# A change to a kernel

A Trainium2 kernel in Tile for eight cores. Each change is traced through the code before it is run; then its result is given, and at the end why.

## The inputs

From the reference program:

~~~python
kernel_name = 'mk_conv_preact_d2_conv_nhwc256_836ebb'
~~~

The reference program's inputs, by name, type and shape, before any split over the cores:

~~~text
x: bfloat16 [1, 128, 256, 256]
L0_conv_nonbatched_bias: bfloat16 [1, 8, 256, 256]
L0_conv_Wq: bfloat16 [256, 256]
L0_conv_Wk: bfloat16 [256, 256]
L0_conv_Wv: bfloat16 [256, 256]
L0_conv_Wg: bfloat16 [256, 256]
L0_conv_gating_bias: bfloat16 [256]
L0_conv_Wo: bfloat16 [256, 256]
L0_conv_bo: bfloat16 [256]
L1_conv_mask: bfloat16 [1, 128, 256]
L1_conv_nonbatched_bias: bfloat16 [1, 8, 256, 256]
L1_conv_w_qkv: bfloat16 [768, 256]
L1_conv_w_gate: bfloat16 [256, 256]
L1_conv_gating_bias: bfloat16 [256]
L1_conv_w_o: bfloat16 [256, 256]
L1_conv_b_o: bfloat16 [256]
~~~

## The kernel

This version passes the check below. Parts that the changes do not touch are left out, as marked.

~~~python
import numpy as np
import concourse.libnrt as ln
from concourse import mybir
from concourse.kernels.custom_comms.operand import get_peer_info
BF = mybir.dt.bfloat16
F32 = mybir.dt.float32
AF = mybir.ActivationFunctionType
OP = mybir.AluOpType
AX = mybir.AxisListType
GROUPS = [list(range(8))]
SCALE = 32.0 ** -0.5
NROW = 16
NPAIR = 8
NU = 4 * NPAIR
REC_MAX = 2.0**8
REC_MIN = 2.0**-60
BIAS_SQ_MAX = 1600.0
LOGICAL = {a.logical: a for a in (ln.ArmIdentity(k, n=128) for k in range(128))}
def input_shard_spec():
    return {
        "x": (None, ("core_a", "core_b", "hbm"), None, None),
        "L1_conv_mask": (None, ("core_a", "core_b", "hbm"), None),
    }
def col(ap_1d, tile_, nc, eng):
    eng.dma_start(out=tile_, in_=ap_1d.rearrange("(k p) -> p k", p=128))
def kernel(tc, ins, outs):
# ... lines 27 to 33 left out
    ident = cp.tile([128, 128], BF, name="ident")
    grp = cp.tile([128, 128], F32, name="grp")
    ones_bf = cp.tile([128, 1], BF, name="ones_bf")
# ... lines 37 to 40 left out
    ones_r = cp.tile([1, 128], BF, name="ones_r")
    nc.gpsimd.memset(ones_r[:], 1.0)
    ones_f = cp.tile([128, 128], F32, name="ones_f")
    nc.gpsimd.memset(ones_f[:], 1.0)
    x1T = cp.tile([128, 2, NROW * 256], BF, name="x1T")
    expB1 = cp.tile([128, 8, 2, 256], BF, name="expB1")
    W1 = cp.tile([128, 5, 2, 256], BF, name="W1")
    em = cp.tile([128, 2, NROW], F32, name="em")
    bo_b = cp.tile([128, 256], BF, name="bo_b")
    vecs = cp.tile([128, 3, 2], BF, name="vecs")
    gbh = cp.tile([128, 2, 2], F32, name="gbh")
    rec0 = cp.tile([128, NROW * 2, 2, 4], F32, name="rec0")
    rec1 = cp.tile([128, NROW * 2, 2, 4], F32, name="rec1")
    st1 = cp.tile([128, 2, 2, NPAIR + 1], F32, name="st1")
    bmax = cp.tile([128, 4], F32, name="bmax")
    nrm = cp.tile([128, 2, 4], F32, name="nrm")
    l0_cm = tc.sbuf_pool(name="l0", bufs=1)
    lp = l0_cm.__enter__()
    xT = lp.tile([128, 2, NROW * 256], BF, name="xT")
    expB0 = lp.tile([128, 8, 2, 256], BF, name="expB0")
    W0 = lp.tile([128, 5, 2, 256], BF, name="W0")
    st_cm = tc.sbuf_pool(name="st", bufs=1)
    sp = st_cm.__enter__()
    x_nat = sp.tile([128, NROW, 2, 256], BF, name="x_nat")
    wn = sp.tile([128, 2, 5, 2, 256], BF, name="wn")
    bn = sp.tile([128, 2, 8, 2, 256], BF, name="bn")
    mk = sp.tile([NROW, 256], BF, name="mk")
    mke = sp.tile([NROW, 256], BF, name="mke")
    sst = sp.tile([128, 4], F32, name="sst")
    scr = sp.tile([128, 128], F32, name="scr")
# ... lines 71 to 83 left out
    def load_w(l, js=range(5)):
        return [nc.sync.dma_start(out=wn[:, l, j], in_=wsrc[l][j].rearrange("(b p) c -> p b c", p=128)) for j in js]
    def load_b(l, hs=((0, 4), (4, 8))):
        return [
            nc.sync.dma_start(out=bn[:, l, a:b], in_=bsrc[l][0, a:b].rearrange("h (p t) k -> p h t k", t=2)) for a, b in hs
        ]
    load_w(0, (0, 1))
    load_b(0, ((0, 4), (4, 6)))
    bo0 = cp.tile([128, 2], F32, name="bo0")
    psS_cm = tc.psum_pool(name="psS", bufs=2)
    psS = psS_cm.__enter__()
# ... lines 95 to 100 left out
    zero = sp.tile([128, 512], BF, name="zero")
    nc.vector.memset(zero[:], 0.0)
    def warm_pe(n=1):
        warm = psV.tile([128, 512], F32, name="pv")
        for w in range(n):
            nc.tensor.matmul(warm[:], zero[:, 0:128], zero[:], start=True, stop=True)
    warm_pe(8)
    gram2 = psS.tile([128, 2, 2, 256], F32, name="S")
    sums2 = psS.tile([128, 2, 2, 256], F32, name="S")
    gram = [gram2[:, b].rearrange("p a b -> p (a b)") for b in range(2)]
    sums = [sums2[:, b].rearrange("p a b -> p (a b)") for b in range(2)]
    def ppt():
        return psP.tile([128, 512], F32, name="pp")
    def evac(eng, dst, src, scale=None):
        if eng == 0:
            nc.vector.tensor_copy(dst, src) if scale is None else nc.vector.tensor_scalar(dst, src, scale, None, OP.mult)
        else:
            nc.scalar.activation(dst, src, AF.Copy, scale=1.0 if scale is None else scale)
    def x_transposes(p, eng, bank=None):
        tv = (ppt()[:] if bank is None else bank).bitcast(BF).rearrange("p (b c) -> p b c", b=2)
        for b in range(2):
            for i in range(4):
                nc.tensor.transpose(tv[:, b, i * 128 : i * 128 + 128], x_nat[:, 2 * p + i // 2, i % 2, b * 128 : b * 128 + 128], ident[:])
        fin = lambda: evac(eng, xT[:, :, p * 512 : p * 512 + 512], tv)
        return fin() if bank is None else fin
    def prep_w(l, W, j, eng):
        n = min(2, 5 - j)
        tv = ppt()[:].bitcast(BF).rearrange("p (j k e) -> p j k e", j=2, k=2)
        for jj in range(n):
            for k in range(2):
                for b in range(2):
                    nc.tensor.transpose(tv[:, jj, k, b * 128 : b * 128 + 128], wn[:, l, j + jj, b, k * 128 : k * 128 + 128], ident[:])
        evac(eng, W[:, j : j + n], tv[:, 0:n], scale=0.5 if j == 4 else None)
    def prep_b(l, E, h, bank=None):
        tv = (ppt()[:] if bank is None else bank).bitcast(BF).rearrange("p (h k q) -> p h k q", h=2, k=2)
        for hh in range(2):
            for kt in range(2):
                for qt in range(2):
                    nc.tensor.transpose(tv[:, hh, kt, qt * 128 : qt * 128 + 128], bn[:, l, h + hh, qt, kt::2], ident[:])
        fin = lambda: nc.scalar.activation(E[:, h : h + 2], tv, AF.Exp)
        return fin() if bank is None else fin
    bsq = {}
    marks = {}
    def bias_sq(l, hb, after):
        b2 = sp.tile([128, 1024], BF, name=f"b2_{l}{hb}")
        v = bn[:, l, 2 * hb : 2 * hb + 2].rearrange("p h t k -> p (h t k)")
        sq = nc.gpsimd.tensor_tensor(b2[:], v, v, OP.mult)
        if after is not None:
            tc.add_manual_dep(
                sq.ins, after.ins.name, mybir.DependencyInfo(mybir.DependencyClass.Sync, mybir.DependencyReason.DATA), reason="fill the gap"
            )
        bsq[(l, hb)] = b2
    def bias_sq_end(part):
        pt = ppt()
        hbs = (0, 1, 2, 3) if part == 0 else (0, 1, 3)
        for n, hb in enumerate(hbs):
            for c in range(8):
                nc.tensor.matmul(
                    pt[:, n * 8 + c : n * 8 + c + 1], bsq[(part, hb)][:, c * 128 : c * 128 + 128], ones_bf[:], start=True, stop=True
                )
        return lambda: nc.vector.tensor_reduce(bmax[:, part : part + 1], pt[:, 0 : 8 * len(hbs)], AX.X, OP.max)
    def bias_sq_act(l, hb):
        junk = sp.tile([128, 1024], BF, name="b2_act")
        v = bn[:, l, 2 * hb : 2 * hb + 2].rearrange("p h t k -> p (h t k)")
        nc.scalar.activation(junk[:], v, AF.Square, scale=40.0 / 70.0, accum_out=bmax[:, hb : hb + 1])
# ... lines 166 to 173 left out
    late = load_w(0, (2, 3)) + load_b(0, ((6, 8),)) + load_w(0, (4,))
# ... lines 175 to 177 left out
    late.append(nc.sync.dma_start(out=bo_b[:], in_=ins["L1_conv_b_o"][:].unsqueeze(0).to_broadcast([128, 256])))
    late.append(nc.sync.dma_start(out=mk[:], in_=ins["L1_conv_mask"][0]))
    late += load_w(1) + load_b(1)
    for d in late:
        tc.add_manual_dep(
            d.ins, pay_last.ins.name, mybir.DependencyInfo(mybir.DependencyClass.Sync, mybir.DependencyReason.DATA), reason="load order"
        )
    def gather(l, payload):
        allst = cp.tile([128, 8, 4], F32, name=f"allst{l}")
        with tc.collective(replica_groups=GROUPS, shared_outs=[allst[:]], sems=1) as cc:
            cc.remote_dma_broadcast_einops(allst[:], payload, remote_sem=cc.sems[0], repeat="R p f -> S p R f")
            cc.wait_inc(cc.sems[0], 16, acquire=[allst[:]])
        return allst
    def stats(l, allst):
        tot = wk.tile([128, 4], F32, name="tot")
        nc.vector.tensor_reduce(tot[:], allst[:].rearrange("p r f -> p f r"), AX.X, OP.add)
        pt = ppt()
        nc.tensor.matmul(pt[:, 0:4], grp[:], tot[:], start=True, stop=True)
        mv = cp.tile([128, 2], F32, name=f"mv{l}")
        nc.vector.tensor_copy(mv[:], pt[:, 0:2])
        mvs[l] = mv
        var = wk.tile([128, 2], F32, name="var")
        nc.vector.scalar_tensor_tensor(var[:], mv[:], -1.0, mv[:], OP.mult, OP.mult)
        nc.vector.scalar_tensor_tensor(var[:], pt[:, 2:4], 1e-5, var[:], OP.add, OP.add)
        marks["pow"] = nc.gpsimd.tensor_tensor(nrm[:, l, 0:2], var[:], half[:], OP.pow)
    mvs = {}
    half = cp.tile([128, 2], F32, name="half")
    nc.gpsimd.memset(half[:], -0.5)
    allst0 = gather(0, sst[:])
    prep_w(0, W0, 0, 1)
    x_transposes(0, 0)
    spare = [psS.tile([128, 2, 2, 256], F32, name="S")[:].rearrange("p a b c -> p a (b c)") for _ in range(2)]
# ... lines 210 to 216 left out
    evs = [prep_b(0, expB0, 4, spare[1][:, 0]), x_transposes(2, 1, psV.tile([128, 512], F32, name="pv")[:])]
    for f in evs:
        f()
    def vec_prep():
        nc.vector.tensor_scalar(gbh[:, 0], vecs[:, 0], 0.5, None, OP.mult)
        nc.vector.tensor_scalar(gbh[:, 1], vecs[:, 2], 0.5, None, OP.mult)
        nc.vector.tensor_copy(bo0[:], vecs[:, 1])
    def mask_exp():
        m1 = sp.tile([NROW, 256], F32, name="m1")
        nc.vector.tensor_scalar(m1[:], mk[:], -1.0, 1e9, OP.add, OP.mult)
        nc.scalar.activation(mke[:], m1[:], AF.Exp)
    def mask_prep():
        t = ppt()[:].bitcast(BF)
        for kt in range(2):
            nc.tensor.transpose(t[:, kt * 16 : kt * 16 + 16], mke[:, kt::2], ident[0:16, 0:16])
        return lambda: nc.vector.tensor_copy(em[:].rearrange("p k r -> p (k r)"), t[:, 0:32])
    def make_layer(l, src, W, E, rec, finish_pair, extra, tail):
        st = {}
        def get(p):
            return st.setdefault(p, {})
        def xn(p):
            d = get(p)
            d["xn"] = wk.tile([128, 2, 512], BF, name="xn")
            if p == 0:
                for c in (slice(0, 512),):
                    for k in range(2):
                        nc.vector.tensor_scalar(
                            d["xn"][:, k, c], src[:, k, c], mvs[l][:, k : k + 1], nrm[:, l, k : k + 1], OP.subtract, OP.mult
                        )
                nc.vector.scalar_tensor_tensor(nrm[:, l, 2:4], mvs[l][:], -1.0, nrm[:, l, 0:2], OP.mult, OP.mult)
                return
            for k in range(2):
                eng = nc.vector if l == 1 and k == 1 else nc.gpsimd
                marks["xn"] = eng.tensor_scalar(
                    d["xn"][:, k], src[:, k, 512 * p : 512 * p + 512], nrm[:, l, k : k + 1], nrm[:, l, 2 + k : 3 + k], OP.mult, OP.add
                )
        def proj_T(p, j, name, b, c0=0, n=512, eng=0):
            d = get(p)
            if name not in d:
                d[name] = wk.tile([128, 2, 512], BF, name=name)
            t = ppt()
            for k in range(2):
                nc.tensor.matmul(
                    t[:, 0:n], W[:, j, k, b * 128 : b * 128 + 128], d["xn"][:, k, c0 : c0 + n], start=(k == 0), stop=(k == 1)
                )
            dst = d[name][:, b, c0 : c0 + n]
            if j == 3:
                nc.scalar.activation(dst, t[:, 0:n], AF.Tanh, bias=gbh[:, l, b : b + 1], scale=0.5)
            else:
                evac(eng, dst, t[:, 0:n])
        def proj_V(p, half):
            d = get(p)
            if half == 0:
                d["v"] = wk.tile([128, 4, 8, 33], BF, name="v")
                if l == 0:
                    nc.gpsimd.memset(d["v"][:, :, :, 32:33], 1.0)
                else:
                    for r in range(2):
                        nc.vector.tensor_copy(
                            d["v"][:, 2 * r : 2 * r + 2, :, 32], em[:, :, 2 * p + r].unsqueeze(2).to_broadcast([128, 2, 8])
                        )
            t = ppt()
            for tt in range(2):
                for k in range(2):
                    c0 = half * 256 + tt * 128
                    nc.tensor.matmul(t[:, tt * 256 : tt * 256 + 256], d["xn"][:, k, c0 : c0 + 128], W[:, 2, k], start=(k == 0), stop=(k == 1))
            if l == 0:
                evac(
                    1 if half == 0 and p else 0,
                    d["v"][:, 2 * half : 2 * half + 2, :, 0:32],
                    t[:].rearrange("p (t h c) -> p t h c", t=2, h=8),
                )
            else:
                for tt in range(2):
                    dst = d["v"][:, 2 * half + tt, :, 0:32]
                    tv = t[:, tt * 256 : tt * 256 + 256].rearrange("p (h c) -> p h c", h=8)
                    e = em[:, tt, 2 * p + half : 2 * p + half + 1]
                    if half == 0 and p:
                        nc.scalar.activation(dst, tv, AF.Copy, scale=e)
                    else:
                        nc.vector.tensor_scalar(dst, tv, e, None, OP.mult)
        def qk(s):
            p, i = divmod(s, 4)
            row, hg = divmod(i, 2)
            d = get(p)
            S = [psS.tile([128, 2, 2, 256], F32, name="S") for _ in range(2)]
            for kt in range(2):
                for h4 in range(4):
                    a = 32 * h4
                    nc.tensor.matmul(
                        S[h4 // 2][:, h4 % 2, kt],
                        d["k"][a : a + 32, hg, row * 256 + kt * 128 : row * 256 + kt * 128 + 128],
                        d["q"][a : a + 32, hg, row * 256 : row * 256 + 256],
                        start=True,
                        stop=True,
                        tile_position=(a, 0),
                    )
            for half in range(2):
                P = wk.tile([128, 2, 2, 256], BF, name="P", bufs=4)
                nc.scalar.activation(P[:], S[half][:], AF.Exp, scale=SCALE)
                d[("P", i, half)] = P
        def mult_split(s):
            p, i = divmod(s, 4)
            d = get(p)
            P = d.pop(("P", i, 0))
            PB = wk.tile([128, 2, 2, 256], BF, name="PB", bufs=7)
            h0 = (i % 2) * 4
            for h, eng in enumerate((nc.gpsimd, nc.vector)):
                m = eng.tensor_tensor(
                    PB[:, h].rearrange("p b c -> p (b c)"),
                    P[:, h].rearrange("p b c -> p (b c)"),
# ... lines 328 to 333 left out
        def mult(s, half):
            p, i = divmod(s, 4)
            hg = i % 2
            d = get(p)
            P = d.pop(("P", i, half))
            PB = wk.tile([128, 2, 2, 256], BF, name="PB", bufs=7)
            h0 = hg * 4 + half * 2
            eng = nc.gpsimd if half == 0 and 1 <= s else nc.vector
            marks["mult"] = eng.tensor_tensor(
                PB[:].rearrange("p a b c -> p (a b c)"),
                P[:].rearrange("p a b c -> p (a b c)"),
                E[:, h0 : h0 + 2].rearrange("p a b c -> p (a b c)"),
                OP.mult,
            )
            if eng is nc.gpsimd:
                marks["pool_mult"] = marks["mult"]
            d[("PB", i, half)] = PB
        def pv(s, between=None):
            p, i = divmod(s, 4)
            row, hg = divmod(i, 2)
            d = get(p)
            d["pv"] = psV.tile([128, 512], F32, name="pv")[:, 0:264].rearrange("p (t h c) -> p t h c", t=2, h=4)
            for h4 in range(4):
                PB = d[("PB", i, h4 // 2)]
                for qt in range(2):
                    for kt in range(2):
                        nc.tensor.matmul(
                            d["pv"][:, qt, h4],
                            PB[:, h4 % 2, kt, qt * 128 : qt * 128 + 128],
                            d["v"][:, 2 * row + kt, hg * 4 + h4],
                            start=(kt == 0),
                            stop=(kt == 1),
                        )
            rc = rec[:, (2 * p + row) * 2 + hg]
            nc.vector.reciprocal(rc, d["pv"][:, :, :, 32])
            if between:
                between()
            if hg == 0:
                d["w"] = wk.tile([128, 2, 256], BF, name="w")
            nc.vector.tensor_tensor(
                d["w"][:, :, hg * 128 : hg * 128 + 128].rearrange("p t (h c) -> p t h c", h=4),
                d["pv"][:, :, :, 0:32],
                rc.unsqueeze(3).to_broadcast([128, 2, 4, 32]),
                OP.mult,
            )
            if hg == 1:
                d[("w", row)] = d["w"]
        def g1(p):
            d = get(p)
            d["g1"] = wk.tile([128, 2, 512], BF, name="g1")
            nc.vector.tensor_scalar(d["g1"][:], d["g"][:], 1.0, None, OP.add)
        def gate(p, row):
            d = get(p)
            w = d.pop(("w", row))
            wT = ppt()[:].bitcast(BF)[:, 0:512].rearrange("p (b q) -> p b q", b=2)
            for b in range(2):
                for qt in range(2):
                    nc.tensor.transpose(wT[:, b, qt * 128 : qt * 128 + 128], w[:, qt, b * 128 : b * 128 + 128], ident[:])
            if row == 0:
                d["gT"] = wk.tile([128, 2, 512], BF, name="gT")
            nc.vector.tensor_tensor(
                d["gT"][:, :, row * 256 : row * 256 + 256], wT, d["g1"][:, :, row * 256 : row * 256 + 256], OP.mult
            )
        fill = {}
        def build():
            def at(s, f):
                fill.setdefault(s, []).append(f)
            for p in range(NPAIR):
                b = 4 * p
                last = p == NPAIR - 1
                at(b - 3 if p else -1, lambda p=p: xn(p))
                if p == 0:
                    for n, name in enumerate(("q", "k")):
                        for blk, c0, when in ((0, 0, -1), (1, 0, 0), (0, 256, 1), (1, 256, 2)):
                            eng = 0
                            at(when, lambda n=n, name=name, blk=blk, c0=c0, eng=eng: proj_T(0, n, name, blk, c0, 256, eng))
                else:
                    at(b - 2, lambda p=p: proj_T(p, 0, "q", 0))
                    at(b - 2, lambda p=p: proj_T(p, 1, "k", 0, eng=1 if p == 1 else l))
                    at(b - 1, lambda p=p: proj_T(p, 0, "q", 1))
                    at(b - 1, lambda p=p: proj_T(p, 1, "k", 1, eng=int(p == 1 and l == 0)))
                at(b if p else 1, lambda p=p: proj_V(p, 0))
                at(b + 1 if p else 2, lambda p=p: proj_V(p, 1))
                at(b + 1 if p else 2, lambda p=p: proj_T(p, 3, "g", 0))
                at(b + (2 if last else 3), lambda p=p: proj_T(p, 3, "g", 1))
                if not (last and l == 1):
                    at(b + (3 if last else 4), lambda p=p: g1(p))
            for p in range(NPAIR):
                b = 4 * p
                last = p == NPAIR - 1
                fin = finish_pair(p, get)
                if not last:
                    at(b + 4, lambda p=p: gate(p, 0))
                    at(b + 6, lambda p=p: gate(p, 1))
                for k, f in fin:
                    at(k, f)
            for k, f in extra:
                at(k, f)
        def run(lo=-9, hi=999):
            if not fill:
                build()
            for s in range(max(lo, int(min(fill))), min(hi, NU - 1)):
                if s >= 0:
                    qk(s)
                late = 3 <= s <= NU - 4
                if s >= 1 and not late:
                    mult(s - 1, 1)
                for f in fill.get(s - 0.25, []) + fill.get(s, []):
                    f()
                if s >= 0:
                    mult(s, 0)
                for f in fill.get(s + 0.5, []):
                    f()
                if s >= 2:
                    pv(s - 2, (lambda: mult(s - 1, 1)) if late else None)
            if hi < NU:
                return
            assert max(fill) <= NU + 2
            tail(qk, mult, mult_split, pv, gate, g1, get, fill)
        return run
    def fin0(p, get):
        def piece(b, c0, n, idx):
            d = get(p)
            t = ppt()
            for k in range(2):
                nc.tensor.matmul(
                    t[:, 0:n], W0[:, 4, k, b * 128 : b * 128 + 128], d["gT"][:, k, c0 : c0 + n], start=(k == 0), stop=(k == 1)
                )
            dst = slice(512 * p + c0, 512 * p + c0 + n)
            nc.vector.scalar_tensor_tensor(
                x1T[:, b, dst], t[:, 0:n], bo0[:, b : b + 1], xT[:, b, dst], OP.add, OP.add, accum_out=st1[:, 0, b, idx : idx + 1]
            )
        def square(b, c0, n, idx, eng=1):
            sq = lp.tile([128, 512], BF, name=f"sq{eng}")
            src = x1T[:, b, 512 * p + c0 : 512 * p + c0 + n]
            acc = st1[:, 1, b, idx : idx + 1]
            if eng:
                nc.scalar.activation(sq[:, 0:n], src, AF.Square, accum_out=acc)
            else:
                nc.vector.scalar_tensor_tensor(sq[:, 0:n], src, 1.0, src, OP.mult, OP.mult, accum_out=acc)
        b0 = 4 * p
        if p < NPAIR - 1:
            late = p == NPAIR - 2
            return [
                (b0 + (7 if late else 8), lambda: piece(0, 0, 512, p)),
                (b0 + (8 if late else 9), lambda: piece(1, 0, 512, p)),
                (b0 + (8 if late else 10), lambda: square(0, 0, 512, p)),
                (b0 + (9 if late else 12), lambda: square(1, 0, 512, p)),
            ]
        res = []
        for row in range(2):
            for b in range(2):
                res.append((NU + 1 + row, lambda b=b, row=row: piece(b, 256 * row, 256, p + row)))
            if row == 1:
                res.append((NU + 2, lambda: bias_sq_act(1, 2)))
            for b in range(2):
                res.append((NU + 1 + row, lambda b=b, row=row: square(b, 256 * row, 256, p + row, eng=0 if row and b else 1)))
        return res
    extra0 = [
        (0, lambda: prep_w(0, W0, 2, 0)),
        (0, lambda: prep_b(0, expB0, 6)),
        (0, vec_prep),
        (2, lambda: prep_w(0, W0, 4, 1)),
    ]
    extra0 += [(k, lambda i=i: x_transposes(3 + i, 0)) for i, k in enumerate((5, 9, 13, 17, 21))]
    def tail0(qk, mult, mult_split, pv, gate, g1, get, fill):
        last = NU - 1
        def go(k):
            for f in fill.get(k, []):
                f()
        qk(last)
        mult(last - 1, 1)
        pv(last - 2)
        go(last)
        mult_split(last)
        pv(last - 1)
        prep_w(1, W1, 0, 1)
        fill_s = psS.tile([128, 2, 2, 256], F32, name="S")[:, 0].rearrange("p a b -> p (a b)")
        def keep(n):
            for _ in range(n):
                nc.tensor.matmul(fill_s, W0[:, 4, 0, 0:128], W0[:, 0:2, 0], start=True, stop=True)
        keep(3)
        mult(last, 1)
        gate(NPAIR - 1, 0)
        go(last + 1)
        pv(last)
        go(last + 2)
        keep(3)
        gate(NPAIR - 1, 1)
        go(last + 3)
    make_layer(0, xT, W0, expB0, rec0, fin0, extra0, tail0)()
    for l, hb in ((0, 2), (0, 3), (1, 0)):
        bias_sq(l, hb, marks["pool_mult"])
    pay1 = wk.tile([128, 4], F32, name="pay1")
    nc.vector.tensor_reduce(pay1[:], st1[:].rearrange("p a b c -> p (a b) c"), AX.X, OP.add)
    allst1 = gather(1, pay1[:])
    prep_w(1, W1, 2, 0)
    prep_b(1, expB1, 0)
    prep_w(1, W1, 4, 1)
    mask_exp()
    warm_pe(4)
    stats(1, allst1)
    for hb in (1, 3):
        bias_sq(1, hb, marks["pow"])
    spare = psS.tile([128, 2, 2, 256], F32, name="S")[:].rearrange("p a b c -> p a (b c)")
    prep_b(1, expB1, 2)
    evs = [prep_b(1, expB1, 4, spare[:, 0]), prep_b(1, expB1, 6, spare[:, 1])]
    for f in evs:
        f()
    late1 = [
        (-1, lambda: warm_pe(2)),
        (-1, lambda: mask_prep()()),
        (0, lambda: bias_sq_end(0)()),
        (1, lambda: warm_pe(1)),
        (3, lambda: bias_sq_end(1)()),
    ]
    oks = cp.tile([128, 3], F32, name="oks")
    def check(n, rec, a, b):
        rf = rec[:, a:b].rearrange("p a b c -> p (a b c)")
        okc = wk.tile([128, 256], F32, name="okc", bufs=1)
        oc = okc[:, 0 : (b - a) * 8]
        nc.vector.tensor_scalar(oc, rf, REC_MAX, None, OP.is_le)
        nc.vector.scalar_tensor_tensor(oc, rf, REC_MIN, oc, OP.is_ge, OP.mult, accum_out=oks[:, n : n + 1])
    def early_checks():
        check(1, rec1, 0, 24)
        bok = wk.tile([128, 2], F32, name="bok")
        nc.vector.tensor_reduce(bok[:, 0:1], bmax[:, 0:3], AX.X, OP.max)
        nc.vector.tensor_scalar(bok[:, 1:2], bok[:, 0:1], BIAS_SQ_MAX, None, OP.is_le)
        nc.vector.tensor_tensor(oks[:, 0:1], oks[:, 0:1], bok[:, 1:2], OP.mult)
    late1 += [(4, lambda: check(0, rec0, 0, 32)), (26, early_checks)]
    sender = []
    send_flag = []
    tail_o = []
    flag_in = cp.tile([128, 1], F32, name="flag_in")
    flag_all = cp.tile([128, 8, 1], F32, name="flag_all")
    ov = out[0, :, :, :].rearrange("(g r) (p t) c -> p g r t c", r=NROW, t=2)
    chunks = [(2 * i, 0, 2) for i in range(NPAIR - 3)] + [(NROW - 6 + i, 0, 1) for i in range(2)]
    chunks += [(NROW - 4 + r, t, 0) for r in range(4) for t in range(2)]
    FREE = 8
    def fin_piece(p, get, r):
        d = get(p)
        if r == 0:
            d["o"] = wk.tile([128, 1024], BF, name="o", bufs=2)
        t = ppt()
        for tt in range(2):
            c0 = r * 256 + tt * 128
            dst = t[:, tt * 256 : tt * 256 + 256]
            for k in range(2):
                nc.tensor.matmul(dst, d["gT"][:, k, c0 : c0 + 128], W1[:, 4, k], start=(k == 0), stop=False, skip_group_check=True)
            for k in range(2):
                nc.tensor.matmul(
                    dst[:, k * 128 : k * 128 + 128],
                    x1T[:, k, 512 * p + c0 : 512 * p + c0 + 128],
                    ident[:],
                    start=False,
                    stop=(k == 1),
                    skip_group_check=True,
                )
        nc.vector.tensor_tensor(
            d["o"][:, r * 512 : r * 512 + 512].rearrange("p (t c) -> p t c", t=2),
            t[:].rearrange("p (t c) -> p t c", t=2),
            bo_b[:].unsqueeze(1).to_broadcast([128, 2, 256]),
            OP.add,
        )
    def fin1(p, get):
        def piece(r):
            fin_piece(p, get, r)
        b0 = 4 * p
        if p < NPAIR - 3:
            return [
                (b0 + 5, lambda: piece(0)),
                (b0 + 8, lambda: piece(1)),
                (b0 + 9.5, lambda: sender[0](p, get(p)["o"][:])),
            ]
        if p == NPAIR - 1:
            return []
        if p == NPAIR - 3:
            return [
                (b0 + 5, lambda: piece(0)),
                (b0 + 6.5, lambda: sender[0](p, get(p)["o"][:, 0:512])),
                (b0 + 6.75, lambda: piece(1)),
                (b0 + 8, lambda: sender[0](p + 1, get(p)["o"][:, 512:1024])),
            ]
        return [
            (b0 + 5, lambda: piece(0)),
            (b0 + 6, lambda: sender[0](p + 1, get(p)["o"][:, 0:256])),
            (b0 + 6, lambda: sender[0](p + 2, get(p)["o"][:, 256:512])),
        ]
    def out_pre(p, r, t):
        nc.tensor.matmul(
            t.rearrange("p (t c) -> p t c", t=2),
            ones_r[:],
            bo_b[0:1, :].unsqueeze(1).to_broadcast([1, 2, 256]),
            start=True,
            stop=False,
            skip_group_check=True,
        )
        for tt in range(2):
            c0 = 512 * p + r * 256 + tt * 128
            for k in range(2):
                dst = t[:, tt * 256 + k * 128 : tt * 256 + k * 128 + 128]
                nc.tensor.matmul(dst, x1T[:, k, c0 : c0 + 128], ident[:], start=False, stop=False, skip_group_check=True)
    def out_row(d, r, t, o, engs, ci):
        for tt in range(2):
            c0 = r * 256 + tt * 128
            dst = t[:, tt * 256 : tt * 256 + 256]
            for k in range(2):
                nc.tensor.matmul(dst, d["gT"][:, k, c0 : c0 + 128], W1[:, 4, k], start=False, stop=(k == 1), skip_group_check=True)
        for tt in range(2):
            half = slice(256 * tt, 256 * tt + 256)
            evac(engs[tt], o[:, half], t[:, half])
            sender[0](ci + tt, o[:, half])
    def warm_pp(n):
        warm = ppt()
        for w in range(n):
            nc.tensor.matmul(warm[:], W1[:, 4, 0, 0:128], W1[:, 0:2, 0], start=True, stop=True)
    def tail1(qk, mult, mult_split, pv, gate, g1, get, fill):
        last = NU - 1
        p6, p7 = NPAIR - 2, NPAIR - 1
        nch = len(chunks)
        d6, d7 = get(p6), get(p7)
        o14, o15 = [wk.tile([128, 512], BF, name=f"o{r}", bufs=1) for r in (14, 15)]
        tail_o.extend((d6["o"], o14, o15))
        warm_pp(1)
        qk(last)
        mult(last - 1, 1)
        fin_piece(p6, get, 1)
        for t in range(2):
            sender[0](nch - 6 + t, d6["o"][:, 512 + 256 * t : 768 + 256 * t])
        pv(last - 2)
        g1(p7)
        t14 = ppt()[:]
        out_pre(p7, 0, t14)
        mult_split(last)
        gate(p7, 0)
        pv(last - 1)
        t15 = psS.tile([128, 2, 2, 256], F32, name="S")[:, 0].rearrange("p a b -> p (a b)")
        out_pre(p7, 1, t15)
        mult(last, 1)
        out_row(d7, 0, t14, o14, (1, 1), nch - 4)
        pv(last)
        check(2, rec1, 24, 32)
        gate(p7, 1)
        okp = ppt()
        nc.tensor.matmul(okp[:, 0:3], ones_f[:], oks[:], start=True, stop=True)
        oksum = wk.tile([128, 1], F32, name="oksum")
        nc.vector.tensor_reduce(oksum[:], okp[:, 0:3], AX.X, OP.add)
        nc.vector.tensor_scalar(flag_in[:], oksum[:], 128.0 * 512, None, OP.not_equal)
        send_flag[0]()
        out_row(d7, 1, t15, o15, (1, 0), nch - 2)
    layer1 = make_layer(1, x1T, W1, expB1, rec1, fin1, late1, tail1)
    layer1(hi=4)
    ms_cm.__exit__(None, None, None)
    st_cm.__exit__(None, None, None)
    l0_cm.__exit__(None, None, None)
    rv_cm = tc.sbuf_pool(name="rv", bufs=1)
    rv = rv_cm.__enter__()
    recv = [rv.tile([128, 7, n * 512 or 256], BF, name=f"recv{i}") for i, (r0, t0, n) in enumerate(chunks)]
    with tc.collective(
        replica_groups=GROUPS, shared_outs=[t[:] for t in recv] + [flag_all[:]], sems=len(chunks) + 2
    ) as cc:
        def send(i, o):
            r0, t0, n = chunks[i]
            for arm in tc.SwitchCoreId([mybir.EngineType.Pool, mybir.EngineType.SP], n=128):
                r = arm.logical % 8
                base = arm.logical - r
                if r != 0:
                    peer = get_peer_info(arm.pa, LOGICAL[base].pa)
                    cc.remote_dma(
                        recv[i][:, r - 1, :],
                        o,
                        remote_sem=cc.sems[i],
                        pid=peer.peer_pid,
                        routing_id=peer.peer_routing_id,
                        dma_engine_mask=peer.peer_dma_mask,
                        local_sem=cc.sems[len(chunks) + 1] if i >= len(chunks) - FREE else None,
                    )
                    if i == len(chunks) - 1:
                        cc.wait_inc(
                            cc.sems[len(chunks) + 1],
                            FREE * bin(peer.peer_dma_mask).count("1"),
                            acquire_for_writing=[t[:] for t in tail_o],
                            block_collective=True,
                        )
                else:
                    tot = 0
                    for rr in range(1, 8):
                        tot += bin(get_peer_info(LOGICAL[base + rr].pa, arm.pa).peer_dma_mask).count("1")
                    own = ov[:, 0, r0, t0] if n == 0 else ov[:, 0, r0 : r0 + n].rearrange("p r t c -> p r (t c)")
                    nc.sync.dma_start(out=own, in_=o if n == 0 else o.rearrange("p (r f) -> p r f", r=n))
                    cc.wait_inc(cc.sems[i], tot, acquire=[recv[i][:]])
                    if n == 0:
                        nc.sync.dma_start(out=ov[:, 1:8, r0, t0], in_=recv[i][:])
                    for rr in range(n):
                        nc.sync.dma_start(
# ... lines 729 to 734 left out
        ms_cm.__enter__()
        sender.append(send)
        send_flag.append(
            lambda: cc.remote_dma_broadcast_einops(
                flag_all[:], flag_in[:], remote_sem=cc.sems[len(chunks)], repeat="R p f -> S p R f"
# ... lines 740 to 744 left out
    flag_i = cp.tile([1, 1], mybir.dt.int32, name="flag_i")
    nc.vector.tensor_reduce(flag_i[:], flag_all[0:1].rearrange("p r f -> p (r f)"), AX.X, OP.max)
    rv_cm.__exit__(None, None, None)
    for c in (psV_cm, psP_cm, psS_cm, work_cm):
        c.__exit__(None, None, None)
    flag = nc.values_load(flag_i[0:1, 0:1], min_val=0, max_val=1)
    with tc.If(flag != 0):
        safe_path(tc, ins, out[0], dict(ident=ident, grp=grp, ones_bf=ones_bf, bo_b=bo_b, gbh=gbh, nrm=nrm, half=half, wsrc=wsrc, bsrc=bsrc))
    const.__exit__(None, None, None)
def local_stats(nc, x_nat, gram, sums, c, scr, sst):
    for t in range(2 * NROW):
        for b in range(2):
            blk = x_nat[:, t // 2, t % 2, b * 128 : b * 128 + 128]
            nc.tensor.matmul(gram[b][:, 0:128], blk, blk, start=(t == 0), stop=(t == 2 * NROW - 1))
            nc.tensor.matmul(sums[b][:, 0:1], blk, c["ones_bf"][:], start=(t == 0), stop=(t == 2 * NROW - 1))
    for b in range(2):
        nc.vector.tensor_copy(sst[:, b : b + 1], sums[b][:, 0:1])
        nc.vector.scalar_tensor_tensor(
            scr[:], gram[b][:, 0:128], 1.0, c["ident"][:], OP.mult, OP.mult, accum_out=sst[:, 2 + b : 3 + b]
        )
def safe_path(tc, ins, ov, c):
    nc = tc.nc
    ident = c["ident"]
    x = ins["x"]
    with tc.sbuf_pool(name="s_res", bufs=1) as rs:
        xs = rs.tile([128, NROW, 2, 256], BF, name="xs")
        wt = rs.tile([128, 5, 2, 256], BF, name="wt")
        bias = rs.tile([128, 8, 2, 256], BF, name="bias")
        bob = rs.tile([128, 2, 256], BF, name="bob")
        for r in range(NROW):
            nc.sync.dma_start(out=xs[:, r], in_=x[0, r].rearrange("(t p) c -> p t c", p=128))
        for l in range(2):
            if l == 1:
                with tc.psum_pool(name="s_st", bufs=1) as pst:
                    gram = [pst.tile([128, 512], F32, name=f"sg{b}") for b in range(2)]
                    sums = [pst.tile([128, 512], F32, name=f"ss{b}") for b in range(2)]
                    sst = rs.tile([128, 4], F32, name="s_sst")
                    scr = rs.tile([128, 128], F32, name="s_scr")
                    local_stats(nc, xs, gram, sums, c, scr, sst)
                    allst = rs.tile([128, 8, 4], F32, name="s_all")
# ... lines 785 to 787 left out
                    tot = rs.tile([128, 4], F32, name="s_tot")
                    nc.vector.tensor_reduce(tot[:], allst[:].rearrange("p r f -> p f r"), AX.X, OP.add)
                    pt = pst.tile([128, 512], F32, name="s_pt")
                    nc.tensor.matmul(pt[:, 0:4], c["grp"][:], tot[:], start=True, stop=True)
                    mv = rs.tile([128, 2], F32, name="s_mv")
                    nc.vector.tensor_copy(mv[:], pt[:, 0:2])
                    var = rs.tile([128, 2], F32, name="s_var")
                    nc.vector.scalar_tensor_tensor(var[:], mv[:], -1.0, mv[:], OP.mult, OP.mult)
                    nc.vector.scalar_tensor_tensor(var[:], pt[:, 2:4], 1e-5, var[:], OP.add, OP.add)
                    nc.gpsimd.tensor_tensor(c["nrm"][:, 1, 0:2], var[:], c["half"][:], OP.pow)
                    nc.vector.scalar_tensor_tensor(c["nrm"][:, 1, 2:4], mv[:], -1.0, c["nrm"][:, 1, 0:2], OP.mult, OP.mult)
            with tc.sbuf_pool(name=f"s_wk{l}", bufs=2) as sw:
                safe_layer(tc, ins, c, l, rs, sw, xs, wt, bias, bob)
        with tc.sbuf_pool(name="s_rv", bufs=1) as rv:
            recv = rv.tile([128, 7, NROW * 512], BF, name="s_recv")
            tiny = rs.tile([128, 2], F32, name="s_tiny")
            tinyall = rs.tile([128, 8, 2], F32, name="s_tinyall")
# ... lines 805 to 835 left out
def safe_layer(tc, ins, c, l, rs, sw, xs, wt, bias, bob):
    nc = tc.nc
    ident = c["ident"]
    nrm = c["nrm"]
    with tc.psum_pool(name=f"s_ps{l}", bufs=2) as ps, tc.psum_pool(name=f"s_pt{l}", bufs=2) as pst:
        def mm():
            return ps.tile([128, 512], F32, name="s_mm")
        def tr():
            return pst.tile([128, 1024], BF, name="s_tr")
        for j in range(5):
            wn = sw.tile([128, 2, 256], BF, name="s_wn")
            nc.sync.dma_start(out=wn[:], in_=c["wsrc"][l][j].rearrange("(b p) c -> p b c", p=128))
            t = tr()
            for k in range(2):
                for b in range(2):
                    nc.tensor.transpose(t[:, k * 256 + b * 128 : k * 256 + b * 128 + 128], wn[:, b, k * 128 : k * 128 + 128], ident[:])
            nc.vector.tensor_scalar(
                wt[:, j], t[:, 0:512].rearrange("p (k e) -> p k e", k=2), 0.5 if j == 4 else 1.0, None, OP.mult
            )
        nc.sync.dma_start(out=bias[:], in_=c["bsrc"][l][0].rearrange("h (t p) k -> p h t k", p=128))
        bo_src = ins["L0_conv_bo"] if l == 0 else ins["L1_conv_b_o"]
        nc.sync.dma_start(out=bob[:], in_=bo_src[:].unsqueeze(0).unsqueeze(0).to_broadcast([128, 2, 256]))
        for r in range(NROW):
            t = tr()
            for b in range(2):
                for tt in range(2):
                    nc.tensor.transpose(t[:, b * 256 + tt * 128 : b * 256 + tt * 128 + 128], xs[:, r, tt, b * 128 : b * 128 + 128], ident[:])
            xn = sw.tile([128, 2, 256], BF, name="s_xn")
            for b in range(2):
                nc.vector.tensor_scalar(
                    xn[:, b], t[:, b * 256 : b * 256 + 256], nrm[:, l, b : b + 1], nrm[:, l, 2 + b : 3 + b], OP.mult, OP.add
                )
            qkg = []
            for j in (0, 1, 3):
                p = mm()
                for b in range(2):
                    for k in range(2):
                        nc.tensor.matmul(p[:, b * 256 : b * 256 + 256], wt[:, j, k, b * 128 : b * 128 + 128], xn[:, k], start=(k == 0), stop=(k == 1))
                o = sw.tile([128, 2, 256], BF, name=f"s_q{j}")
                for b in range(2):
                    if j == 3:
                        nc.scalar.activation(o[:, b], p[:, b * 256 : b * 256 + 256], AF.Tanh, bias=c["gbh"][:, l, b : b + 1], scale=0.5)
                    else:
                        nc.vector.tensor_copy(o[:, b], p[:, b * 256 : b * 256 + 256])
                qkg.append(o)
            q, k_, g = qkg
            p = mm()
            for tt in range(2):
                for k in range(2):
                    nc.tensor.matmul(p[:, tt * 256 : tt * 256 + 256], xn[:, k, tt * 128 : tt * 128 + 128], wt[:, 2, k], start=(k == 0), stop=(k == 1))
            v = sw.tile([128, 2, 256], BF, name="s_v")
            nc.vector.tensor_copy(v[:], p[:].rearrange("p (t e) -> p t e", t=2))
            if l == 1:
                mk = sw.tile([128, 256], BF, name="s_mk")
                nc.sync.dma_start(out=mk[:], in_=ins["L1_conv_mask"][0, r].unsqueeze(0).to_broadcast([128, 256]))
                mb = sw.tile([128, 256], F32, name="s_mb")
                nc.vector.tensor_scalar(mb[:], mk[:], -1.0, 1e9, OP.add, OP.mult)
            for h in range(8):
                hb, ho = divmod(h, 4)
                a = 32 * ho
                lg = mm()
                lf = sw.tile([128, 2, 256], F32, name="s_lf")
                pr = sw.tile([128, 2, 256], BF, name="s_pr")
                mx = sw.tile([128, 2], F32, name="s_mx")
                sm = sw.tile([128, 2], F32, name="s_sm")
                for qt in range(2):
                    dst = lg[:, qt * 256 : qt * 256 + 256]
                    nc.tensor.matmul(
                        dst, q[a : a + 32, hb, qt * 128 : qt * 128 + 128], k_[a : a + 32, hb], start=True, stop=True, tile_position=(a, 0)
                    )
                    if l == 1:
                        nc.vector.scalar_tensor_tensor(lf[:, qt], dst, SCALE, mb[:], OP.mult, OP.add)
                        nc.vector.tensor_tensor(lf[:, qt], lf[:, qt], bias[:, h, qt], OP.add)
                    else:
                        nc.vector.scalar_tensor_tensor(lf[:, qt], dst, SCALE, bias[:, h, qt], OP.mult, OP.add)
                nc.vector.tensor_reduce(mx[:], lf[:], AX.X, OP.max, negate=True)
                for qt in range(2):
                    nc.scalar.activation(lf[:, qt], lf[:, qt], AF.Exp, bias=mx[:, qt : qt + 1], accum_out=sm[:, qt : qt + 1])
                nc.vector.reciprocal(sm[:], sm[:])
                for qt in range(2):
                    nc.vector.tensor_scalar(pr[:, qt], lf[:, qt], sm[:, qt : qt + 1], None, OP.mult)
                t = tr()
                for kt in range(2):
                    for qt in range(2):
                        nc.tensor.transpose(t[:, kt * 256 + qt * 128 : kt * 256 + qt * 128 + 128], pr[:, qt, kt * 128 : kt * 128 + 128], ident[:])
                pT = sw.tile([128, 2, 256], BF, name="s_pT")
                nc.vector.tensor_copy(pT[:], t[:, 0:512].rearrange("p (k q) -> p k q", k=2))
                w = mm()
                for qt in range(2):
                    for kt in range(2):
                        nc.tensor.matmul(w[:, qt * 32 : qt * 32 + 32], pT[:, kt, qt * 128 : qt * 128 + 128], v[:, kt, h * 32 : h * 32 + 32], start=(kt == 0), stop=(kt == 1))
                if h == 0:
                    wn_ = sw.tile([128, 2, 256], BF, name="s_w")
# ... lines 929 to 933 left out
            gT = sw.tile([128, 2, 256], BF, name="s_gT")
# ... lines 935 to 941 left out
            tmp = sw.tile([128, 2, 256], F32, name="s_tmp")
# ... lines 943 to 945 left out
~~~

## The check

Each version is built for the chip and then run in the instruction-level simulator with its race detector on. The run must end, and the outputs must be finite and agree with the reference within bounds. A version can fail by a data race, a semaphore race, a deadlock, NaN or inf, wrong values, a read of memory that it has not written, or a refusal by the build. The simulator fills memory that was never written with NaN and refuses most reads of bytes that still belong to an earlier tile. Tile gives a tile its slot at its first write; tiles of one tag take their slots in the order in which the code first writes them, while other ready work may be reordered; a deadlock over slots is found when the kernel is built.

## Change 1, to the kernel above

~~~diff
--- before.py
+++ after.py
@@ -448,7 +448,7 @@
                     pv(s - 2, (lambda: mult(s - 1, 1)) if late else None)
             if hi < NU:
                 return
-            assert max(fill) <= NU + 2
+            assert max(fill) < NU
             tail(qk, mult, mult_split, pv, gate, g1, get, fill)
         return run
     def fin0(p, get):
@@ -472,23 +472,61 @@
             else:
                 nc.vector.scalar_tensor_tensor(sq[:, 0:n], src, 1.0, src, OP.mult, OP.mult, accum_out=acc)
         b0 = 4 * p
-        if p < NPAIR - 1:
-            late = p == NPAIR - 2
-            return [
-                (b0 + (7 if late else 8), lambda: piece(0, 0, 512, p)),
-                (b0 + (8 if late else 9), lambda: piece(1, 0, 512, p)),
-                (b0 + (8 if late else 10), lambda: square(0, 0, 512, p)),
-                (b0 + (9 if late else 12), lambda: square(1, 0, 512, p)),
-            ]
-        res = []
-        for row in range(2):
+        if p == NPAIR - 1:
+            return []
+        if p == NPAIR - 2:
+            return [(b0 + 7, lambda: piece(0, 0, 512, p))]
+        return [
+            (b0 + 8, lambda: piece(0, 0, 512, p)),
+            (b0 + 9, lambda: piece(1, 0, 512, p)),
+            (b0 + 10, lambda: square(0, 0, 512, p)),
+            (b0 + (12 if p < NPAIR - 3 else 11), lambda: square(1, 0, 512, p)),
+        ]
+    def square0(p, b):
+        sq = lp.tile([128, 512], BF, name="sq1")
+        nc.scalar.activation(
+            sq[:], x1T[:, b, 512 * p : 512 * p + 512], AF.Square, accum_out=st1[:, 1, b, p : p + 1]
+        )
+    def last_row(row, t, d):
+        c0 = 512 * (NPAIR - 1) + 256 * row
+        idx = NPAIR - 1 + row
+        def pre():
+            nc.tensor.matmul(
+                t.rearrange("p (b c) -> p b c", b=2), ident[:], xT[:, :, c0 : c0 + 256], start=True, stop=False, skip_group_check=True
+            )
+        def mm():
             for b in range(2):
-                res.append((NU + 1 + row, lambda b=b, row=row: piece(b, 256 * row, 256, p + row)))
-            if row == 1:
-                res.append((NU + 2, lambda: bias_sq_act(1, 2)))
+                for k in range(2):
+                    nc.tensor.matmul(
+                        t[:, b * 256 : b * 256 + 256],
+                        W0[:, 4, k, b * 128 : b * 128 + 128],
+                        d["gT"][:, k, 256 * row : 256 * row + 256],
+                        start=False,
+                        stop=(k == 1),
+                        skip_group_check=True,
+                    )
+        def squares():
             for b in range(2):
-                res.append((NU + 1 + row, lambda b=b, row=row: square(b, 256 * row, 256, p + row, eng=0 if row and b else 1)))
-        return res
+                sq = lp.tile([128, 512], BF, name="sq1")
+                nc.scalar.activation(
+                    sq[:, 0:256],
+                    t[:, b * 256 : b * 256 + 256],
+                    AF.Square,
+                    bias=bo0[:, b : b + 1],
+                    accum_out=st1[:, 1, b, idx : idx + 1],
+                )
+        def evacs():
+            for b in range(2):
+                nc.vector.scalar_tensor_tensor(
+                    x1T[:, b, c0 : c0 + 256],
+                    t[:, b * 256 : b * 256 + 256],
+                    bo0[:, b : b + 1],
+                    zero[:, 0:256],
+                    OP.add,
+                    OP.add,
+                    accum_out=st1[:, 0, b, idx : idx + 1],
+                )
+        return pre, mm, squares, evacs
     extra0 = [
         (0, lambda: prep_w(0, W0, 2, 0)),
         (0, lambda: prep_b(0, expB0, 6)),
@@ -512,15 +550,37 @@
         def keep(n):
             for _ in range(n):
                 nc.tensor.matmul(fill_s, W0[:, 4, 0, 0:128], W0[:, 0:2, 0], start=True, stop=True)
-        keep(3)
+        p6, d6, d7 = NPAIR - 2, get(NPAIR - 2), get(NPAIR - 1)
+        t0 = ppt()[:]
+        pre0, mm0, sq0, ev0 = last_row(0, t0, d7)
+        pre0()
+        keep(2)
         mult(last, 1)
         gate(NPAIR - 1, 0)
-        go(last + 1)
+        square0(p6, 0)
         pv(last)
-        go(last + 2)
+        t6 = ppt()
+        for k in range(2):
+            nc.tensor.matmul(t6[:], W0[:, 4, k, 128:256], d6["gT"][:, k, :], start=(k == 0), stop=(k == 1))
+        mm0()
+        sq0()
+        dst = slice(512 * p6, 512 * p6 + 512)
+        nc.vector.scalar_tensor_tensor(
+            x1T[:, 1, dst], t6[:], bo0[:, 1:2], xT[:, 1, dst], OP.add, OP.add, accum_out=st1[:, 0, 1, p6 : p6 + 1]
+        )
+        square0(p6, 1)
+        t1 = psS.tile([128, 2, 2, 256], F32, name="S")[:, 0].rearrange("p a b -> p (a b)")
+        pre1, mm1, sq1, ev1 = last_row(1, t1, d7)
+        pre1()
+        keep(2)
+        gate(NPAIR - 1, 1)
+        ev0()
+        keep(1)
+        mm1()
         keep(3)
-        gate(NPAIR - 1, 1)
-        go(last + 3)
+        sq1()
+        ev1()
+        bias_sq_act(1, 2)
     make_layer(0, xT, W0, expB0, rec0, fin0, extra0, tail0)()
     for l, hb in ((0, 2), (0, 3), (1, 0)):
         bias_sq(l, hb, marks["pool_mult"])
@@ -555,7 +615,6 @@
         nc.vector.tensor_scalar(oc, rf, REC_MAX, None, OP.is_le)
         nc.vector.scalar_tensor_tensor(oc, rf, REC_MIN, oc, OP.is_ge, OP.mult, accum_out=oks[:, n : n + 1])
     def early_checks():
-        check(1, rec1, 0, 24)
         bok = wk.tile([128, 2], F32, name="bok")
         nc.vector.tensor_reduce(bok[:, 0:1], bmax[:, 0:3], AX.X, OP.max)
         nc.vector.tensor_scalar(bok[:, 1:2], bok[:, 0:1], BIAS_SQ_MAX, None, OP.is_le)
@@ -657,6 +716,7 @@
         warm_pp(1)
         qk(last)
         mult(last - 1, 1)
+        check(1, rec1, 0, 24)
         fin_piece(p6, get, 1)
         for t in range(2):
             sender[0](nch - 6 + t, d6["o"][:, 512 + 256 * t : 768 + 256 * t])
~~~

### Trace

1. Hunks in order.
 - `run`: the assert becomes `max(fill) < NU` (32), for both layers.
 - `fin0`: pair 7 returns nothing, pair 6 keeps only `piece(0, 0, 512, p)` at 31, and pair 5 moves its second square from 32 to 31. New `square0` uses tag `sq1`. New `last_row` uses PSUM `t`, `xT`, `W0[:, 4]`, `zero`, `bo0` and `st1` columns 7 and 8.
 - `tail0`: tiles `t0`, `t6` (tag `pp`) and `t1` (tag `S`) appear; `go(last + 1)` to `go(last + 3)` vanish; `bias_sq_act(1, 2)` becomes a direct call.
 - `early_checks` and `tail1`: `check(1, rec1, 0, 24)` moves from slot 26 to the tail.

2. Does the new assert hold?
 - Layer 0: pair 7 has b = 28, so its gate projections come at 29 and 30 and `g1` at b+3 = 31. Pair 6 (b0 = 24) has gates at 28 and 30 and its piece at 31. Pair 5 (b0 = 20) has 28, 29, 30, 31. Pair 4 ends at 28. The maximum is 31.
 - Layer 1: the last `g1` is not filled in. Pair 6 ends at 30, pair 5 at 28, and the extras at 26. The maximum is 30.
 - Both are below 32. The loop runs s up to 30, and `go(last)` runs 31, so no entry is lost.

3. Is every `st1` element written before `tensor_reduce(pay1[:], ...)`? The tile has [2, 2, 9] columns.
 - Pairs 0 to 5 write both sums and both squares from the fill; pair 5's last square at 31 follows its `piece(1, ...)` at 29.
 - Pair 6: sum b=0 comes from slot 31 and sum b=1 from the `t6` instruction with `st1[:, 0, 1, p6 : p6 + 1]`. The squares come from `square0(p6, 0)` and `square0(p6, 1)`.
 - Pair 7: `idx = NPAIR - 1 + row` gives 7 and 8, with sums in `ev0`/`ev1` and squares in `sq0`/`sq1`, for b = 0 and 1.
 - All 36 are covered, each once.

4. Does `last_row` compute the same residual?
 - `pre` multiplies `ident` by `xT[:, :, c0 : c0 + 256]`, 2 x 256 = 512 fp32 columns, exactly one 2 KiB bank, with `start=True`. So t[:, b*256 + c] holds xT[:, b, c0 + c].
 - `mm` adds `W0[:, 4, k, b * 128 : ...]` times `gT[:, k, 256 * row : ...]` with `start=False`, onto columns that were all just written. The Trainium skill's PSUM page says a matmul without the first flag adds where the bit is set, and `pre` set it on all 512 columns.
 - Could a later start clear those bits before `mm`? `keep` writes `fill_s`, an S tile, while `t0` is a `pp` tile. `t1` is a different S tile from `fill_s`, both live. `gate` and `t6` take other `pp` slots. No start lands in the accumulating bank.
 - c0 is 3584 and 3840, ending at 4096, the end of `xT`.

5. Are the squares and evacuations right and legal?
 - `activation(..., AF.Square, bias=bo0[:, b : b + 1])` gives (t + bo)^2 from fp32 PSUM. Earlier the bf16 value of x1T was squared, so the difference is a rounding in a statistic. `bo0` is fp32 [128, 2], filled by `vec_prep` in slot 0.
 - `evacs` computes (t + bo0) + zero with one PSUM tensor input and one SBUF input, output bf16 in SBUF, accumulator fp32. That is the operand form of the old piece with `zero` in place of `xT`.
 - `zero` is [128, 512], memset at the start, and its pool `st` stays open until after `layer1(hi=4)`. Bytes are valid.
 - ACT and DVE both read bank `t0`. Would that collide? Tile tracks accesses by bank and serializes two engines on one bank of a tensor, so `ev0` follows `sq0`.

6. Can the `pp` slots lock?
 - `t0` is first written by `pre0` and last read by `ev0`, and between them `gate(NPAIR - 1, 0)`, `t6` and `gate(NPAIR - 1, 1)` need `pp` slots. The pool's count is in left-out lines.
 - Two slots suffice: `t0` keeps one; the other goes to gate 0's `wT`, freed by its DVE multiply, then to `t6`, freed by its DVE add, then to gate 1's `wT`.
 - Is one slot possible? Layer 1's `t14 = ppt()[:]` is written by `out_pre`, then `gate(p7, 0)` takes another `pp`, whose result `out_row` needs for `t14`. With one slot that would be a cycle, so the printed kernel already implies at least two.
 - If `t6` were to take `t0`'s slot, it would wait for `ev0`, which needs `mm0`, written behind `t6`'s matmuls on PE; with two slots `t6` takes the other one. No cycle with two slots.

7. Tag `S` has two slots. `qk(last)` uses two, read by the exponentials. `fill_s` takes the first freed, `t1` the second. `fill_s` ends with `keep(3)` after `mm1`; `t1` ends with `ev1`. The next S tile, `spare`, comes afterwards. `t1` needs gate 1's `gT` and no new S tile. Progress holds.

8. Reads moved in the tail.
 - `gate(7, 0)` pops `("w", 0)`, set in `pv(29)`, called as `pv(last - 2)`; its `g1` comes from slot 31.
 - `gate(7, 1)` follows `pv(last)`, which sets `("w", 1)`.
 - `t6` reads `d6["gT"]` after pair 7's `gT` has been first written; the old order also read it there (`gate`, then `go(last + 1)`), and neither pair's `gT` needs the other's release if two slots exist. With one slot the old order would have locked, since pair 7's first write would need a release that follows through `piece(1, ...)` of pair 6; that piece needs only gate 6, so one slot would merely delay, not cycle. The same holds now for `t6`, which needs no `gT` of pair 7.
 - Correction to the last point with one `pp` free slot: under one `gT` slot, gate 0's multiply would hold its `wT` until `t6` released `gT`, and `t6` would need that `pp` slot while `t0` held the other. This would be a cycle only if the work pool had a single buffer and `pp` exactly two. Tile `w` shows more: with `d["w"]` for row 1 first written in `pv(30)`, after gate 0 in layer 1, no constraint follows; but `xn(p)` and the `q`/`k` projections of the next pair are laid out to run while the last pair's are read. For instance `proj_T(p, 0, "q", 0)` writes the new `q` at b-2, while `qk(b-1)` of the previous pair still reads its `q`, and its block 1 is written at b-1. Buffers of one would have the double buffering defeated, and explicit `bufs=1` on `okc` and `o14` points to a default above one. The exact number is in left-out lines.

9. Tag `sq1` in pool `lp` has one slot; every writer is an ACT activation whose output nobody reads, so each tile is released by its own writer. The removed `sq0` only frees space. `bias_sq_act(1, 2)` still writes `bmax[:, 2:3]` before `early_checks` reads `bmax[:, 0:3]` at slot 26.

10. Does the moved `check` still feed the flag? It reads rec1 rows 0 to 23, the last written by `pv(23)` at s = 25, and writes `oks[:, 1:2]`. `okp` multiplies `oks[:]` after `check(2, ...)`, so all three columns are written. `early_checks` touches only `oks[:, 0:1]`, set by `check(0, ...)` at 4. `okc` has one buffer, used by DVE alone.

11. Forecast: no fault follows from the printed lines. The riskiest access is the long-lived `t0`, held over two gates and `t6`; the layer 1 pattern around `t14` shows a second slot, and `t0`'s own bank sees only `pre0`, `mm0`, `sq0`, `ev0`. The remaining doubt is the unseen pool counts. The version is expected to pass.

Verdict before the run: it passes the check (chance of passing: 88 in 100).

### Result

The version passed the check.

## Why change 1 passed

A near version read memory that it had not written, or went out of bounds:

~~~text
concourse.bass_interp.WorkerFailure: Worker process crashed during simulation: 1 (exit code 1), 2 (exit code 1), 3 (exit code 1), 4 (exit code 1), 5 (exit code 1), 6 (exit code 1), 7 (exit code 1), 8 (exit code 1)
Worker 1 raised RuntimeError: Attempt to read data for sbuf tensor st1_119 (id: 20) accessed memory that's partially uninitialized
(The other workers' errors are in this exception's `raised`, and on stderr.)
~~~

From that version to this one (the hunks that bear on the fault; 6 others are left out):

~~~diff
--- before.py
+++ after.py
@@ -449,5 +449,5 @@
             if hi < NU:
                 return
-            assert max(fill) <= NU + 2
+            assert max(fill) < NU
             tail(qk, mult, mult_split, pv, gate, g1, get, fill)
         return run
@@ -481,5 +481,5 @@
             (b0 + 9, lambda: piece(1, 0, 512, p)),
             (b0 + 10, lambda: square(0, 0, 512, p)),
-            (b0 + 12, lambda: square(1, 0, 512, p)),
+            (b0 + (12 if p < NPAIR - 3 else 11), lambda: square(1, 0, 512, p)),
         ]
     def square0(p, b):
~~~

The place that could break most easily is the removal of `go(last + 1)` to `go(last + 3)`: without the new assert, a fill entry of layer 0 keyed at 32 or more would silently never run. With NU = 32, `run` covers s up to 30 and `go(last)` covers 31.

Pair 5 has b0 = 20, so its second square at `b0 + 12` falls on 32. The line `(b0 + (12 if p < NPAIR - 3 else 11), lambda: square(1, 0, 512, p))` puts it on 31, after `piece(1, 0, 512, p)` at 29. Pair 4 keeps 16 + 12 = 28. The 36 elements of `st1` in each partition then all have a writer: 24 from pairs 0 to 5, 4 from pair 6, 8 from pair 7.

The near version kept plain 12 and the assert `max(fill) <= NU + 2`, which admits 32. So `st1[:, 1, 1, 5]` was never written. The message names `st1` as partially uninitialized; the reader is likely `nc.vector.tensor_reduce(pay1[:], st1[:]...)`, since the message names no instruction.

The deciding rule comes from the code: a key runs only if the loop or a `go` reaches it. The simulator's refusal of unwritten bytes exposes a missed one when bytes that it should have written are read. `assert max(fill) < NU` now stops a key of 32 or more while the kernel is built. In the kernel before the change, `go(last + 1)` ran key 32.

On a chip. No chip run of this version is shown, and a pass in the simulator leaves that open.

The trace in hindsight. The forecast was right. Steps 2 and 3 decided it: they place pair 5's last square at 31 and count all 36 `st1` elements, and the recount agrees.

Step 8 is false where it says "With one slot the old order would have locked": pair 6's `piece(1, ...)` needs only pair 6's gates and a second `pp` slot, so one `gT` slot would delay it, as the step's later words admit.

Step 6 drew its two `pp` slots from the printed `t14` lines. Step 8 rested on the left-out count of the work pool; its default above one was inferred from `bufs=1` and from the order of the projections. The pass settles that the actual counts build without deadlock.

To carry over. When calls that drain a keyed schedule are removed, compute the largest key each producer registers and check that some remaining loop or call reaches it; then count the accumulator columns against their reader.
